# A change to a kernel

A Trainium2 kernel in raw Bass. Each change is traced through the code before it is run; then its result is given, and at the end why.

## The reference

~~~python
import numpy as np
import jax
import jax.numpy as jnp
def _softmax(x, axis=-1):
    return jax.nn.softmax(x, axis=axis)
def _gelu(x):
    return jax.nn.gelu(x, approximate=True)
def _silu(x):
    return jax.nn.silu(x)
def _sigmoid(x):
    return jax.nn.sigmoid(x)
def _layernorm(x, axis=-1, eps=1e-05):
    m = jnp.mean(x, axis=axis, keepdims=True)
    v = jnp.var(x, axis=axis, keepdims=True)
    return (x - m) / jnp.sqrt(v + eps)
def _scatter_add(tgt, idx, src, axis=0):
    return tgt.at[idx].add(src)
def _segment_sum(src, seg, n):
    return jax.ops.segment_sum(src, seg, n)
kernel_name = 'mk_flamingo_gated_d1_seqx_r4_f73c15'
def setup_inputs(seed: int=0):
    np.random.seed(seed)
    _w = jnp.asarray
    def _rec_inputs():
        import jax
        import jax.numpy as jnp
        _rk = jax.random.key(seed)
        x = -0.000125 + 0.9999 * jax.random.normal(jax.random.fold_in(_rk, 1), (64, 128, 256), jnp.float32)
        _lenS = 128 - jax.random.randint(jax.random.fold_in(_rk, 7), (64,), 0, max(1, 128 // 4) + 1, jnp.int32)
        _lenS2 = 128 - jax.random.randint(jax.random.fold_in(_rk, 8), (64,), 0, max(1, 128 // 4) + 1, jnp.int32)
        _ctx_768P = jax.random.normal(jax.random.fold_in(_rk, 11), (64, 16, 192), jnp.float32)
        _ctx_768c = jax.random.dirichlet(jax.random.fold_in(_rk, 511), 0.3 * jnp.ones((16,), jnp.float32), (64, 128))
        _ctx_768t = jnp.einsum('bsk,bkd->bsd', _ctx_768c, _ctx_768P)
        _ctx_768t = _ctx_768t * jax.lax.rsqrt(jnp.mean(jnp.square(_ctx_768t)) + 1e-12) * 0.953939
        ctx_768 = 0.00272024 + 0.999456 * (_ctx_768t + 0.3 * jax.random.normal(jax.random.fold_in(_rk, 611), (64, 128, 192), jnp.float32))
        _g = jax.random.normal(jax.random.fold_in(_rk, 9001), (2, 1), jnp.float32)
        _g = jnp.sign(_g) * jnp.maximum(jnp.abs(_g), 1.0) + (_g == 0) * 1.0
        g_xattn = _g[0]
        g_ffn = _g[1]
        return (x, ctx_768, g_xattn, g_ffn)
    x, ctx_768, g_xattn, g_ffn = _rec_inputs()
    def _L0_xattn_setup():
        import jax, jax.numpy as jnp
        import numpy as np
        N_HEADS = 16
        DIM_EMBED = 256
        DIM_CROSS = 192
        DIM_HEAD = DIM_EMBED // N_HEADS
        key = jax.random.key(seed)
        ks = jax.random.split(key, 10)
        B, Sq, Sk = (8, 1024, 77)
        s_e = 1.0 / np.sqrt(DIM_EMBED)
        s_c = 1.0 / np.sqrt(DIM_CROSS)
        return {'x': jax.random.normal(ks[0], (B, Sq, DIM_EMBED), jnp.float32), 'y': jax.random.normal(ks[1], (B, Sk, DIM_CROSS), jnp.float32), 'wq': jax.random.normal(ks[2], (DIM_EMBED, DIM_EMBED), jnp.float32) * s_e, 'bq': jax.random.normal(ks[3], (DIM_EMBED,), jnp.float32) * 0.01, 'wk': jax.random.normal(ks[4], (DIM_CROSS, DIM_EMBED), jnp.float32) * s_c, 'bk': jax.random.normal(ks[5], (DIM_EMBED,), jnp.float32) * 0.01, 'wv': jax.random.normal(ks[6], (DIM_CROSS, DIM_EMBED), jnp.float32) * s_c, 'bv': jax.random.normal(ks[7], (DIM_EMBED,), jnp.float32) * 0.01, 'wo': jax.random.normal(ks[8], (DIM_EMBED, DIM_EMBED), jnp.float32) * s_e, 'bo': jax.random.normal(ks[9], (DIM_EMBED,), jnp.float32) * 0.01}
    _L0_xattn_all = _L0_xattn_setup()
    _L0_xattn_in = {k: v for k, v in _L0_xattn_all.items() if k in ('wq', 'bq', 'wk', 'bk', 'wv', 'bv', 'wo', 'bo')}
    del _L0_xattn_all
    def _L0_ffn_setup():
        import jax, jax.numpy as jnp
        import numpy as np
        B, K, D = (128, 32, 256)
        E = 32
        H = int(D * 0.25)
        def _rsqrt_uniform(key, shape, d):
            bound = d ** (-0.5)
            return jax.random.uniform(key, shape, jnp.float32, -bound, bound)
        key = jax.random.key(seed)
        ks = jax.random.split(key, 7)
        return {'x': jax.random.normal(ks[0], (B, K, D), jnp.float32), 'router_w': _rsqrt_uniform(ks[1], (E, D), D), 'router_b': _rsqrt_uniform(ks[2], (E,), D), 'weights1': _rsqrt_uniform(ks[3], (E, D, H), H), 'bias1': _rsqrt_uniform(ks[4], (E, H), H), 'weights2': _rsqrt_uniform(ks[5], (E, H, D), D), 'bias2': _rsqrt_uniform(ks[6], (E, D), D)}
    _L0_ffn_all = _L0_ffn_setup()
    _L0_ffn_in = {k: v for k, v in _L0_ffn_all.items() if k in ('router_w', 'router_b', 'weights1', 'bias1', 'weights2', 'bias2')}
    del _L0_ffn_all
    return {'x': x, 'ctx_768': ctx_768, 'g_xattn': g_xattn, 'g_ffn': g_ffn, 'L0_xattn_wq': _L0_xattn_in['wq'], 'L0_xattn_bq': _L0_xattn_in['bq'], 'L0_xattn_wk': _L0_xattn_in['wk'], 'L0_xattn_bk': _L0_xattn_in['bk'], 'L0_xattn_wv': _L0_xattn_in['wv'], 'L0_xattn_bv': _L0_xattn_in['bv'], 'L0_xattn_wo': _L0_xattn_in['wo'], 'L0_xattn_bo': _L0_xattn_in['bo'], 'L0_ffn_router_w': _L0_ffn_in['router_w'], 'L0_ffn_router_b': _L0_ffn_in['router_b'], 'L0_ffn_weights1': _L0_ffn_in['weights1'], 'L0_ffn_bias1': _L0_ffn_in['bias1'], 'L0_ffn_weights2': _L0_ffn_in['weights2'], 'L0_ffn_bias2': _L0_ffn_in['bias2']}
def reference(x, ctx_768, g_xattn, g_ffn, L0_xattn_wq, L0_xattn_bq, L0_xattn_wk, L0_xattn_bk, L0_xattn_wv, L0_xattn_bv, L0_xattn_wo, L0_xattn_bo, L0_ffn_router_w, L0_ffn_router_b, L0_ffn_weights1, L0_ffn_bias1, L0_ffn_weights2, L0_ffn_bias2):
    import jax
    import jax.numpy as jnp
    def _L0_xattn_ref(x, y, wq, bq, wk, bk, wv, bv, wo, bo):
        import jax, jax.numpy as jnp
        import numpy as np
        N_HEADS = 16
        DIM_EMBED = 256
        DIM_CROSS = 192
        DIM_HEAD = DIM_EMBED // N_HEADS
        B, Sq, E = x.shape
        H, D = (N_HEADS, DIM_HEAD)
        q = (x @ wq + bq).reshape(B, Sq, H, D).transpose(0, 2, 1, 3)
        k = (y @ wk + bk).reshape(B, -1, H, D).transpose(0, 2, 1, 3)
        v = (y @ wv + bv).reshape(B, -1, H, D).transpose(0, 2, 1, 3)
        scores = jnp.einsum('bhqd,bhkd->bhqk', q, k) / jnp.sqrt(jnp.asarray(D, x.dtype))
        attn = jax.nn.softmax(scores, axis=-1)
        out = jnp.einsum('bhqk,bhkd->bhqd', attn, v)
        out = out.transpose(0, 2, 1, 3).reshape(B, Sq, E)
        return out @ wo + bo
    def _L0_ffn_ref(x, router_w, router_b, weights1, bias1, weights2, bias2):
        import jax, jax.numpy as jnp
        import numpy as np
        B, K, D = (128, 32, 256)
        E = 32
        H = int(D * 0.25)
        def _rsqrt_uniform(key, shape, d):
            bound = d ** (-0.5)
            return jax.random.uniform(key, shape, jnp.float32, -bound, bound)
        b, k, d = x.shape
        x_flat = x.reshape(-1, d)
        n = x_flat.shape[0]
        logits = x_flat @ router_w.T + router_b
        routed_idx = jnp.argmax(logits, axis=-1)
        def expert_mlp(w1, b1, w2, b2):
            h = jax.nn.relu(x_flat @ w1 + b1)
            return jax.nn.relu(h @ w2 + b2)
        y_all = jax.vmap(expert_mlp)(weights1, bias1, weights2, bias2)
        out_flat = y_all[routed_idx, jnp.arange(n)]
        return out_flat.reshape(b, k, d)
    x = x + jnp.tanh(g_xattn[0]) * _L0_xattn_ref(_layernorm(x, axis=-1), ctx_768, L0_xattn_wq, L0_xattn_bq, L0_xattn_wk, L0_xattn_bk, L0_xattn_wv, L0_xattn_bv, L0_xattn_wo, L0_xattn_bo)
    x = x + jnp.tanh(g_ffn[0]) * _L0_ffn_ref(_layernorm(x, axis=-1), L0_ffn_router_w, L0_ffn_router_b, L0_ffn_weights1, L0_ffn_bias1, L0_ffn_weights2, L0_ffn_bias2)
    return x
_drawn_inputs = setup_inputs
def setup_inputs(seed=0):
    import zlib
    import numpy as np
    out = dict(_drawn_inputs(seed))
    spreads = {}
    factors = {'L0_xattn_bq': 21.483,
     'L0_xattn_bk': 64.0,
     'L0_xattn_bv': 3.998,
     'L0_xattn_bo': 4.152,
     'L0_ffn_bias1': 6.562}
    for name, (base, spread) in spreads.items():
        noise = np.random.default_rng([zlib.crc32(name.encode()), seed]).standard_normal(out[name].shape)
        drawn = base * np.exp(spread * noise) if base else spread * noise
        out[name] = jnp.asarray(drawn.astype(out[name].dtype))
    for name, factor in factors.items():
        out[name] = (out[name] * factor).astype(out[name].dtype)
    return out
~~~

## The kernel

This version passes the check below. Parts that the changes do not touch are left out, as marked.

~~~python
import concourse.bass as bass
from concourse import mybir
from concourse.alu_op_type import AluOpType as ALU
from contextlib import ExitStack
F32, F16, BF16 = mybir.dt.float32, mybir.dt.float16, mybir.dt.bfloat16
U32, I32 = mybir.dt.uint32, mybir.dt.int32
ACT = mybir.ActivationFunctionType
X = mybir.AxisListType.X
P = 128
BATCHES, D, DC = 64, 256, 192
HEADS, DH = 16, 16
E, H = 32, 64
GB = 4
GROUPS = BATCHES // GB
GT = GB * P
TOKENS = BATCHES * P
KT = D // P
HP = HEADS // 2
STACK = 3 * DH
CHUNKS = 16
CH = 4
NPT = 3
LAG = 2
VW = DH + 2
WS = 8.0
MS = 64.0
EPS = 1e-5
ROW = D + 4
REGION = TOKENS + 2 * P
PADS = (E // 2) * REGION
ROWS = PADS + P
TILES_PAD = P
TILES = TOKENS // P + E
PACK = 4
NG = 8
BODY = 24
NOBODY = 1 << 20
PADS_AT = 8
SLICE = E // GROUPS
class Group:
    def __init__(self, off):
        self.off = off
        self.par, self.tri = off % 2, off % 3
    def plus(self, d):
        return Group(self.off + d)
    def real(self):
        return 0 <= self.off < GROUPS
    def count(self, per, k=0):
        return self.off * per + k
    def halved(self, per, k=0):
        return (self.off // 2) * per + k
    def thirds(self, per, k=0):
        return (self.off // 3) * per + k
def wait(eng, sem, value):
    if isinstance(value, int) and value <= 0:
        return
    eng.wait_ge(sem, value)
def build(nc, x, ctx_t, g2, wq, bq, wk, bk, wv, bv, wo, bo, rw, rb, w1, b1, w2, b2, out):
    es = ExitStack()
    with es:
        def sb(name, shape, dt=F32):
            return es.enter_context(nc.sbuf_tensor(name, shape, dt))
        def pb(name):
            return es.enter_context(nc.psum_tensor(name, [P, 512], F32))
        def sem(name):
            return es.enter_context(nc.semaphore(name))
        q_image = nc.dram_tensor("q_image", [2, KT, 2, DH, HP, GT], F16, kind="Internal").ap()
        k_image = nc.dram_tensor("k_image", [2, KT, 2, DH, HP, GT], F16, kind="Internal").ap()
        rows = nc.dram_tensor("expert_rows", [ROWS, ROW], F32, kind="Internal").ap()
        ident = sb("ident", [P, P])
        tri = sb("tri", [P, P], BF16)
# ... lines 72 to 74 left out
        half = sb("half", [P, GB])
# ... lines 76 to 104 left out
        ve1 = sb("ve1", [P, GB])
        rs1 = sb("rs1", [P, GB])
        nm1 = sb("nm1", [P, GB])
        xn = sb("xn", [P, GB, D])
        xt = sb("xt", [P, 2, KT, GT], F16)
        qs = sb("qs", [P, 2, KT, GT], F16)
        ks = sb("ks", [P, 2, KT, GT], F16)
        qstk = sb("qstk", [P, 3, HP, GT], F16)
        kstk = sb("kstk", [P, 3, HP, GT], F16)
        v = sb("v", [P, 3, GB * HEADS * VW])
        mx = sb("mx", [P, GB, HEADS])
        mrow = sb("mrow", [HEADS, GT], F16)
        pt = sb("pt", [P, NPT, CH * P])
        ot = sb("ot", [P, GB, 512])
        rec = sb("rec", [P, GB, HEADS])
        an = ot[:, :, 0:D]
        at = xt
        x2t = xt
        x2 = sb("x2", [P, 2, GB, ROW])
# ... lines 124 to 168 left out
        ido = posn[:].rearrange("p b e -> p (b e)")[:, 0:NG].bitcast(U32)
        yo = [buf[:, b, :] for buf in (xin, xn) for b in range(GB)]
        gn = yin_flat[:, 0:2 * D].rearrange("p (g n) -> p g n", g=2)
        hr = yin_flat[:, 2 * D:2 * D + 2 * P].rearrange("p (g n) -> p g n", g=2)
        b2s = qstk[0:2, 0:2, :, :].rearrange("p a b n -> p (a b n)")
        gx = qs[:].rearrange("p a k t -> p (a k t)")[:, 0:4 * KT * P].rearrange("p (g a k t) -> p g a k t", g=2, a=2, k=KT)
        hs = ks[:].rearrange("p a k t -> p (a k t)")[:, 0:2 * P].rearrange("p (g t) -> p g t", g=2)
        S = [pb("S0"), pb("S1")]
        ST = [pb("ST0"), pb("ST1")]
        AV = [pb("AV0"), pb("AV1")]
        M = [pb("M0"), pb("M1")]
        names = """consts w_in w_in2 w_raw8 w_hi w_lo g_in tanh_done bias_in bv_wide bvwo_ready
        gb_a gb_done row_in pool_set av_set b2_hi b2_lo b2_rows
        ln1_st ln1_mv ln1_sm xn_done y_hi y_t xt_ready xt_hi xt_lo q_ready q_hi q_lo k_ready k_hi k_lo
        v_ready v_done
        s_ready s_max mt_ready m_done st_ready exp_done av_ready av_out o_ready nrm_r nrm_done at_ready
        at_hi at_lo xb_done y_ready x2_done ln2_st ln2_mv ln2_sm xn2_done x2t_ready x2t_hi x2t_lo
        lg_ready lg_done route hot_done rk_ready rk_read rk_link pos_done ids_done
        ew_r8 ew_hi ew_lo
        t_link p_rows t_cols t_tr t_rows
        f_norm f_t f_hi f_lo f_h f_hs f_hr f_hlo f_y f_yr f_out f_carry""".split()
        s_ = {n: sem(n) for n in names}
# ... lines 191 to 199 left out
        pad_out = sem("pad_out")
        pads_done = [sem(f"pads_done{n}") for n in range(E // PADS_AT)]
        t_in = [sem(f"t_in{n}") for n in range(NG)]
        t_out = [sem(f"t_out{n}") for n in range(NG)]
        XN_AT = {0: 0, 1: 1}
        Q_AT = {4: 0, 5: 1}
        K_AT = {7: 0, 8: 1}
        ROUTE_AT = 3
        RANKS_AT = 11
        X2_AT = {12: 1, 14: 0}
        block = es.enter_context(nc.Block())
        def schedule(step):
            for n in range(-4, GROUPS + 2):
                step(Group(n))
        def load_row(eng, row, first, n, top):
            return nc.values_load_multi_w_load_instructions(trow[0:1, row, bass.ds(first, n)], engines=[eng.engine],
                                                            min_val=0, max_val=top)[1]
        def tiles_schedule(eng, fstep, lead, experts=(), scale=1):
            words, held = {}, {}
            def tiles(t):
                def get(d):
                    j = t + d
                    if not 0 <= j < TILES:
                        return None
                    if d in experts and j not in held:
                        held[j] = eng.snap(((words[j // PACK] >> (5 * (j % PACK))) & (E - 1)) * scale)
                    return (j, j % NG, j // NG, held.get(j))
                return get
# ... lines 228 to 232 left out
        def _(sp):
            sp.dma_start(wraw[:, 0:2, :], wq.rearrange("(t p) n -> p t n", p=P)).then_inc(s_["w_in"], 16)
            sp.dma_start(wraw[:, 2:4, :], wk.rearrange("(t p) n -> p t n", p=P)).then_inc(s_["w_in"], 16)
            def load_x(a):
                if not a.real():
                    return
                wait(sp, s_["xn_done"], a.count(1))
                sp.dma_start(xin[:, :, :],
                             x[a.count(GB):a.count(GB, GB), :, :].rearrange("b p n -> p b n")).then_inc(x_in[a.par], 16)
                wait(sp, s_["y_hi"], a.count(3))
                sp.dma_start(yin[:, :, :],
                             ctx_t[:, a.count(GT):a.count(GT, GT)].rearrange("(t p) n -> p t n", p=P)).then_inc(y_in[a.par], 16)
# ... lines 245 to 249 left out
            sp.dma_start(bo_b[:, :], bo.partition_broadcast(P)).then_inc(s_["bias_in"], 16)
            sp.dma_start(b1c[:, :], b1).then_inc(s_["bias_in"], 16)
            sp.dma_start(b2raw[:, :], b2).then_inc(s_["bias_in"], 16)
            sp.dma_start(rw_raw[:, :, :], rw.rearrange("(t p) n -> p t n", p=P)).then_inc(s_["bias_in"], 16)
            sp.dma_start(rb_b[:, :], rb.partition_broadcast(P)).then_inc(s_["bias_in"], 16)
            sp.dma_start(wraw2[:, 0:2, :], wv.rearrange("(t p) n -> p t n", p=P)).then_inc(s_["w_in2"], 16)
            sp.dma_start(wraw2[:, 2:4, :], wo.rearrange("(t p) n -> p t n", p=P)).then_inc(s_["w_in2"], 16)
            sp.wait_ge(s_["pool_set"], 1)
            sp.dma_start(rows[PADS:PADS + P, :], pad[:, :]).then_inc(pad_out, 16)
            for buf in range(3):
                for t in range(KT):
                    sp.dma_start(kstk[64 * t + STACK:64 * t + STACK + 1, buf, :, :],
                                 ms_row[:].unsqueeze(1).to_broadcast([1, HP, GT])).then_inc(s_["row_in"], 16)
            sp.wait_ge(s_["row_in"], 16 * 6)
            def send_max(n1):
                if n1.real():
                    wait(sp, s_["m_done"], n1.count(1, 1))
                    for half in range(2):
                        sp.dma_start(qstk[64 * half + STACK:64 * half + STACK + 1, n1.tri, :, :],
                                     mrow[HP * half:HP * half + HP, :]).then_inc(m_in[n1.par], 16)
            def step(s):
                a, n1, g = s.plus(3), s.plus(1), s
                if s.off > -4:
                    load_x(s.plus(4))
                if a.real():
                    for t in range(KT):
                        wait(sp, s_["q_hi"], a.count(2, t + 1))
                        sp.dma_start(q_image[a.par, t, 1].rearrange("d j n -> j d n"), qs[:, 0, t, :]
                                     ).then_inc(q_out, 16)
                    for t in range(KT):
                        wait(sp, s_["q_lo"], a.count(2, t + 1))
                        sp.dma_start(q_image[a.par, t, 0].rearrange("d j n -> j d n"), qs[:, 1, t, :]
                                     ).then_inc(q_out, 16)
                    for t in range(KT):
                        wait(sp, s_["k_hi"], a.count(2, t + 1))
                        sp.dma_start(k_image[a.par, t, 0].rearrange("d j n -> j d n"), ks[:, 0, t, :]
                                     ).then_inc(k_out, 16)
                    for t in range(KT):
                        wait(sp, s_["k_lo"], a.count(2, t + 1))
                        sp.dma_start(k_image[a.par, t, 1].rearrange("d j n -> j d n"), ks[:, 1, t, :]
                                     ).then_inc(k_out, 16)
                    wait(sp, s_["ew_r8"], a.count(2))
                    wait(sp, s_["ew_lo"], a.count(2))
                    sp.dma_start(w1r[:, :], w1[:, a.count(SLICE * KT * H):a.count(SLICE * KT * H, SLICE * KT * H)]).then_inc(ew_in, 16)
                    sp.dma_start(w2r[:, :], w2[:, a.count(SLICE * D):a.count(SLICE * D, SLICE * D)]).then_inc(ew_in, 16)
                send_max(n1)
                if a.real():
                    def stack(dst, src, first):
                        for t in range(KT):
                            rows_of = 64 * t
                            sp.dma_start(dst[rows_of:rows_of + DH], src[t, first]).then_inc(stk[a.tri], 16)
                            sp.dma_start(dst[rows_of + DH:rows_of + 3 * DH], src[t].rearrange("a d j n -> (a d) j n")
                                         ).then_inc(stk[a.tri], 16)
                    if g.real():
                        wait(sp, s_["st_ready"], g.count(CHUNKS, CHUNKS))
                    wait(sp, q_out, a.count(64, 64))
                    stack(qstk[:, a.tri, :, :], q_image[a.par], 1)
                    wait(sp, k_out, a.count(64, 64))
                    stack(kstk[:, a.tri, :, :], k_image[a.par], 0)
                if n1.real():
                    wait(sp, s_["x2_done"], n1.count(2))
                    sp.dma_start(xres[:, :, :],
                                 x[n1.count(GB):n1.count(GB, GB), :, :].rearrange("b p n -> p b n")).then_inc(xr_in[n1.par], 16)
            schedule(step)
            sp.wait_ge(s_["b2_lo"], 1)
            sp.wait_ge(s_["st_ready"], CHUNKS * GROUPS)
            for n in range(2):
                sp.dma_start(b2s[n:n + 1, :], b2hl[:, n, :]).then_inc(s_["b2_rows"], 16)
            def pad_rows(k):
                for e in range(PADS_AT * k, PADS_AT * k + PADS_AT, PADS_AT // 2):
                    ends = nc.values_load_multi_w_load_instructions(prow[0:1, e:e + PADS_AT // 2], engines=[sp.engine],
                                                                    min_val=0, max_val=PADS)[1]
                    for r in ends:
                        sp.dma_start(rows[bass.ds(r, P), :], pad[:, :]).then_inc(pads_done[k], 16)
            def pads_landed(k):
                sp.wait_ge(pads_done[k], 16 * PADS_AT)
            sp.wait_ge(s_["p_rows"], 1)
            sp.wait_ge(pad_out, 16)
            pad_rows(0)
            sp.wait_ge(s_["t_rows"], 1)
            wait(sp, scat[0], 16 * GB * GROUPS // 2)
            wait(sp, scat[1], 16 * GB * GROUPS // 2)
            pads_landed(0)
            def tile(n, lap, r):
                wait(sp, s_["f_out"], lap * NG + (n + 1 - NG))
                sp.dma_start(gt[:, n, :], rows[bass.ds(r, P), :]).then_inc(t_in[n], 16)
            def tiles_of(lap):
                for m in range(0, NG, NG // 2):
                    first = load_row(sp, 1, lap * NG + m, NG // 2, PADS)
                    for n in range(NG // 2):
                        tile(m + n, lap, first[n])
            tiles_of(0)
            for k in range(1, E // PADS_AT):
                pad_rows(k)
            for lap in range(1, E // NG):
                pads_landed(lap)
                tiles_of(lap)
            with sp.Fori(E // NG, TILES // NG) as it:
                tiles_of(it)
            for n in range(NG):
                wait(sp, t_out[n], 16 * TILES // NG)
        @block.gpsimd
        def _(pool):
            g_ = nc.gpsimd
            def carry(site):
                return g_.tensor_tensor(carry_p[:, site:site + 1], zero_e[:, 0:1], zero_e[:, 0:1], ALU.add)
            g_.memset(ident[:], 0.0)
            g_.memset(tri[:], 1.0)
            g_.memset(ones[:], 1.0)
            g_.memset(ones16[:], 1.0)
            g_.memset(half[:], -0.5)
            g_.memset(zero_e[:], 0.0)
            g_.memset(eps_c[:], EPS)
# ... lines 363 to 365 left out
            g_.memset(hots[:], 0.0)
            g_.iota(rank_e[:], pattern=[[-1, E]], base=E, channel_multiplier=0, allow_small_or_imprecise_dtypes=True)
            g_.iota(iota_e[:], pattern=[[1, E]], base=0, channel_multiplier=0, allow_small_or_imprecise_dtypes=True)
            g_.iota(jcol[:], pattern=[[0, 1]], base=0, channel_multiplier=1, allow_small_or_imprecise_dtypes=True)
            g_.iota(ids[:], pattern=[[P, GB]], base=-GT, channel_multiplier=1)
            g_.iota(base_e[:].rearrange("p (i o) -> p i o", o=2), pattern=[[REGION, E // 2], [REGION - 1, 2]],
                    base=0, channel_multiplier=0, allow_small_or_imprecise_dtypes=True)
            g_.iota(sign_e[:].rearrange("p (i o) -> p i o", o=2), pattern=[[0, E // 2], [-2, 2]],
                    base=1, channel_multiplier=0, allow_small_or_imprecise_dtypes=True)
            g_.memset(ms_row[:], MS)
            for n in range(PACK):
                g_.memset(places[:, :, n:n + 1], float(E ** n))
            g_.memset(v[:], 1.0)
            g_.memset(x2[:, :, :, D + 3:D + 4], 0.0)
            g_.memset(pad[:], 0.0).then_inc(s_["consts"], 1)
            pool.wait_ge(s_["consts"], 1)
            g_.memset(pad[:, D + 2:D + 3].bitcast(U32), NOBODY)
            g_.tensor_copy(run[:], base_e[:])
            g_.affine_select(out=tri[:], in_=tri[:], compare_op=ALU.is_gt, fill=0.0, base=0,
                             pattern=[[1, P]], channel_multiplier=-1)
            g_.affine_select(out=ident[:], in_=ident[:], compare_op=ALU.not_equal, fill=1.0, base=0,
                             pattern=[[1, P]], channel_multiplier=-1).then_inc(s_["pool_set"], 1)
            pool.wait_ge(s_["pool_set"], 1)
            def norm_scale(mv, st, ve, rs, nm, shift, k0):
                link = s_[st]
                g_.tensor_tensor(ve, mv[:, :, 1], eps_c[:], ALU.add).then_inc(link, 1)
                wait(pool, link, k0(1))
                g_.tensor_tensor(rs, ve, half[:], ALU.pow).then_inc(link, 1)
                wait(pool, link, k0(2))
                g_.tensor_tensor(nm, mv[:, :, 0], rs, ALU.mult).then_inc(link, 1)
                wait(pool, link, k0(3))
                g_.tensor_tensor(shift, nm, minus[:], ALU.mult).then_inc(link, 1)
                wait(pool, link, k0(4))
            def step(s):
# ... lines 400 to 438 left out
                if g.real():
                    wait(pool, xr_in[g.par], g.halved(16, 16))
                    if g.off == 0:
                        pool.wait_ge(s_["gb_done"], 1)
                    g_.tensor_tensor(xres[:, :, :], xres[:, :, :],
                                     gbias[:].unsqueeze(1).to_broadcast([P, GB, D]), ALU.add).then_inc(s_["xb_done"], 1)
# ... lines 445 to 459 left out
            schedule(step)
            def two_tiles(n, lap):
                wait(pool, s_["f_carry"], lap * (NG // 2) + (n // 2 + 1))
                wait(pool, s_["f_out"], lap * NG + (n + 2))
                carry(6).then_inc(s_["f_carry"], 1)
                for m in (n, n + 1):
                    g_.indirect_dma_start(out=out, out_offset=bass.IndirectOffsetOnAxis(ap=ido[:, m:m + 1], axis=0),
                                          in_=yo[m], in_offset=None, bounds_check=TOKENS - 1, oob_is_err=False
                                          ).then_inc(t_out[m], 16)
# ... lines 469 to 473 left out
        def _(act):
            a_ = nc.scalar
            def scaled(raw):
                for t in range(2):
                    a_.activation(raw[:, t, :], raw[:, t, :], ACT.Copy, scale=WS).then_inc(s_["w_raw8"], 1)
# ... lines 479 to 490 left out
            act.wait_ge(s_["w_hi"], 5)
            a_.copy(b2hl[:, 0, :], b2raw[:]).then_inc(s_["b2_hi"], 1)
            a_.copy(rw_s[:, 0, :, :], rw_raw[:]).then_inc(s_["b2_hi"], 1)
            a_.copy(bvb[:], bvc[:].unsqueeze(2).to_broadcast([P, KT, P])).then_inc(s_["bv_wide"], 1)
            act.wait_ge(s_["w_in2"], 32)
# ... lines 496 to 505 left out
            def exp_chunk(g, c):
                act.wait_ge(s_["st_ready"], g.count(CHUNKS, c + 1))
                wait(act, s_["av_ready"], g.count(CHUNKS, c + 1 - NPT))
                a_.activation(pt[:, c % NPT, :], ST[c % 2][:], ACT.Exp,
                              scale=0.25 / (WS * WS)).then_inc(s_["exp_done"], 1)
            def attn_out(g, b):
                act.wait_ge(s_["av_ready"], g.count(CHUNKS, 4 * b + 4))
                wait(act, s_["at_ready"], g.count(2))
                a_.copy(ot[:, b, :], AV[b % 2][:]).then_inc(s_["av_out"], 1)
            def max_row(n1):
                act.wait_ge(s_["mt_ready"], n1.count(1, 1))
                prev = n1.plus(-1)
                if prev.real():
                    wait(act, m_in[prev.par], prev.halved(32, 32))
                a_.activation(mrow[:, :], M[1][0:HEADS, :], ACT.Copy, scale=-1.0 / MS).then_inc(s_["m_done"], 1)
            def expert_raw(a):
                act.wait_ge(ew_in, a.count(32, 32))
                a_.activation(w1r[:], w1r[:], ACT.Copy, scale=WS).then_inc(s_["ew_r8"], 1)
                a_.activation(w2r[:], w2r[:], ACT.Copy, scale=WS).then_inc(s_["ew_r8"], 1)
            def expert_hi(a):
                act.wait_ge(s_["ew_r8"], a.count(2, 2))
                a_.copy(w1s[:, 0, a.count(SLICE * KT * P):a.count(SLICE * KT * P, SLICE * KT * P)].rearrange("p (c u n) -> p c u n", u=2, n=H),
                        w1r[:].rearrange("p (c n) -> p c n", n=H).unsqueeze(2).to_broadcast([P, SLICE * KT, 2, H])
                        ).then_inc(s_["ew_hi"], 1)
                a_.copy(w2s[:, 0, a.count(SLICE * D):a.count(SLICE * D, SLICE * D)], w2r[:]).then_inc(s_["ew_hi"], 1)
            def xt_hi(a, t):
                act.wait_ge(s_["xt_ready"], a.count(2, t + 1))
                wait(act, s_["y_ready"], a.count(2, -6))
                a_.copy(xt[:, 0, t, :], M[t][:]).then_inc(s_["xt_hi"], 1)
            def q_hi(a, t):
                act.wait_ge(s_["q_ready"], a.count(2, t + 1))
                wait(act, q_out, a.count(64))
                a_.activation(qs[:, 0, t, :], M[t][:], ACT.Identity, bias=bqk8[:, 0, t:t + 1]).then_inc(s_["q_hi"], 1)
            def k_hi(a, t):
                act.wait_ge(s_["k_ready"], a.count(2, t + 1))
                wait(act, k_out, a.count(64))
                a_.activation(ks[:, 0, t, :], M[t][:], ACT.Identity, bias=bqk8[:, 1, t:t + 1]).then_inc(s_["k_hi"], 1)
            def x2_whole(a, f, n, t):
                act.wait_ge(s_["x2t_ready"], f.count(2, n + 1))
                act.wait_ge(s_["y_ready"], f.count(2, 2))
                if a.real():
                    act.wait_ge(s_["q_ready"], a.count(2, 2))
                a_.copy(x2t[:, 0, t, :], M[t][:]).then_inc(s_["x2t_hi"], 1)
            def step(s):
                a, n1, g, f = s.plus(3), s.plus(1), s, s.plus(-1)
                for c in range(CHUNKS):
                    if g.real():
                        exp_chunk(g, c)
                        if c % 4 == 2 and c > 4:
                            attn_out(g, c // 4 - 1)
                    if a.real() and c in XN_AT:
                        xt_hi(a, XN_AT[c])
                    if a.real() and c in Q_AT:
                        q_hi(a, Q_AT[c])
                    if a.real() and c in K_AT:
                        k_hi(a, K_AT[c])
                    if f.real() and c in X2_AT:
                        x2_whole(a, f, 1 - X2_AT[c], X2_AT[c])
                if g.real():
                    attn_out(g, 3)
                if n1.real():
                    max_row(n1)
                if g.real():
                    if a.real():
                        act.wait_ge(s_["q_ready"], a.count(2, 2))
                    if f.real():
                        act.wait_ge(s_["lg_ready"], f.count(1, 1))
                    for t in range(KT):
                        act.wait_ge(s_["at_ready"], g.count(2, t + 1))
                        a_.copy(at[:, 0, t, :], S[t][:]).then_inc(s_["at_hi"], 1)
                if a.real():
                    for t in range(2):
                        act.wait_ge(s_["v_ready"], a.count(2, t + 1))
                        wait(act, s_["av_ready"], a.count(CHUNKS, -2 * CHUNKS))
                        heads = 2 * HEADS * VW
                        vv = v[:, a.tri, t * heads:t * heads + heads].rearrange("p (h d) -> p h d", d=VW)[:, :, 0:DH]
                        a_.activation(vv, ST[t][:].rearrange("p (h d) -> p h d", d=DH), ACT.Copy,
                                      scale=1.0 / WS).then_inc(s_["v_done"], 1)
                if a.real():
                    expert_raw(a)
                    expert_hi(a)
            schedule(step)
            act.wait_ge(s_["t_rows"], 1)
            def moved_hi(t):
                j, n, lap, e = t
                act.wait_ge(s_["f_t"], j + 1)
                wait(act, s_["f_h"], j + (-1))
                a_.copy(gx[:, n % 2, 0, :, :], S[n % 2][:, 0:D].rearrange("p (k t) -> p k t", k=KT)).then_inc(s_["f_hi"], 1)
            def hidden(t):
                j, n, lap, e = t
                act.wait_ge(s_["f_h"], j + 1)
                wait(act, s_["f_y"], j + (-1))
                a_.activation(hs[:, n % 2, :], ST[n % 2][:, 0:P], ACT.Relu, bias=b1c[:, bass.ds(e, 1)],
                              scale=1.0 / WS).then_inc(s_["f_hs"], 1)
                a_.activation(hr[H:P, n % 2, :], ST[n % 2][H:P, 0:P], ACT.Relu, bias=b1c[H:P, bass.ds(e, 1)],
                              scale=1.0 / WS).then_inc(s_["f_hr"], 1)
            def relu_out(t):
                j, n, lap, e = t
                act.wait_ge(s_["f_y"], j + 1)
                wait(act, s_["f_out"], j + (-1))
                a_.activation(yr[:, n % 2, :], AV[n % 2][:, 0:D], ACT.Relu, scale=1.0 / WS).then_inc(s_["f_yr"], 1)
            def fstep(at_):
                for d, stage in ((0, moved_hi), (-2, hidden), (-4, relu_out)):
                    t = at_(d)
                    if t is not None:
                        stage(t)
            tiles_schedule(act, fstep, lead=0, experts=(-2,))
        @block.vector
        def _(dve):
            v_ = nc.vector
            def carry(site):
                v_.tensor_copy(carry_v[:, site:site + 1], tg[:, 0:1])
            v_.memset(AV[0][:], 0.0)
            v_.memset(AV[1][:], 0.0).then_inc(s_["av_set"], 1)
            dve.wait_ge(s_["w_hi"], 2)
            v_.tensor_tensor(wq_s[:, 1, :, :], wraw[:, 0:2, :], wq_s[:, 0, :, :], ALU.subtract).then_inc(s_["w_lo"], 1)
            v_.tensor_tensor(wk_s[:, 1, :, :], wraw[:, 2:4, :], wk_s[:, 0, :, :], ALU.subtract).then_inc(s_["w_lo"], 1)
            dve.wait_ge(s_["b2_hi"], 2)
            v_.tensor_tensor(b2hl[:, 1, :], b2raw[:], b2hl[:, 0, :], ALU.subtract).then_inc(s_["b2_lo"], 1)
            v_.tensor_tensor(rw_s[:, 1, :, :], rw_raw[:], rw_s[:, 0, :, :], ALU.subtract).then_inc(s_["w_lo"], 1)
            dve.wait_ge(s_["w_hi"], 6)
            v_.tensor_tensor(wv_s[:, 1, :, :], wraw2[:, 0:2, :], wv_s[:, 0, :, :], ALU.subtract).then_inc(s_["w_lo"], 1)
            dve.wait_ge(s_["bvwo_ready"], 1)
            v_.tensor_tensor(gbias[:], AV[0][:, 0:D], bo_b[:], ALU.add).then_inc(s_["gb_a"], 1)
            dve.wait_ge(s_["gb_a"], 1)
            dve.wait_ge(s_["tanh_done"], 1)
            v_.tensor_scalar(gbias[:], gbias[:], tg[:, 0:1], None, ALU.mult).then_inc(s_["gb_done"], 1)
            dve.wait_ge(s_["w_hi"], 7)
            v_.tensor_tensor(wo_s[:, 1, :, :], wraw2[:, 2:4, :], wo_s[:, 0, :, :], ALU.subtract).then_inc(s_["w_lo"], 1)
            dve.wait_ge(s_["pool_set"], 1)
            def x_stats(b):
                v_.bn_stats(st1[:, b, :], xin[:, b, :]).then_inc(s_["ln1_st"], 1)
            def stats_2(st, mv, st_sem, mv_sem, g, k):
                wait(dve, s_[st_sem], g.count(GB, GB))
                carry(2 * k + g.par)
                for b in range(GB):
                    v_.bn_aggr(mv[:, b, :], st[:, b, :]).then_inc(s_[mv_sem], 1)
            def max_chunk(n1, c):
                dve.wait_ge(s_["s_ready"], n1.count(CHUNKS, c + 1))
                if c == 0:
                    wait(dve, s_["mt_ready"], n1.count(1))
                b, cc = c // 4, c % 4
                v_.reduce_max(mx[:, b, CH * cc:CH * cc + CH], S[(c + 1) % 2][:].rearrange("p (h t) -> p h t", h=CH), X
                              ).then_inc(s_["s_max"], 1)
            def rank_post(r, n):
# ... lines 651 to 668 left out
            def lo_part(dst, src, hi, ready, n, done, bias=None):
                dve.wait_ge(s_[ready], n)
                if bias is None:
                    v_.tensor_tensor(dst, src, hi, ALU.subtract).then_inc(s_[done], 1)
                else:
                    v_.scalar_tensor_tensor(out=dst, in0=src, scalar=bias, in1=hi, op0=ALU.add,
                                            op1=ALU.subtract).then_inc(s_[done], 1)
            def logits(f):
                dve.wait_ge(s_["lg_ready"], f.count(1, 1))
                v_.scalar_tensor_tensor(out=lg[:], in0=M[0][:, 0:GB * E].rearrange("p (b e) -> p b e", b=GB), scalar=1.0 / WS,
                                        in1=rb_b[:].unsqueeze(1).to_broadcast([P, GB, E]), op0=ALU.mult, op1=ALU.add
                                        ).then_inc(s_["lg_done"], 1)
# ... lines 681 to 766 left out
            def then(ins):
                n[0] += 1
                ins.then_inc(link, 1)
                dve.wait_ge(link, n[0])
            def floored(dst, src, add):
                then(v_.tensor_scalar(dst, src, float(add), 1.0 / P, ALU.add, ALU.mult))
                then(v_.tensor_scalar(dst, dst, -0.498, 8388608.0, ALU.add, ALU.add))
                then(v_.tensor_scalar(dst, dst, 8388608.0, 1.0, ALU.subtract, ALU.max))
# ... lines 775 to 805 left out
            def normed(t):
                j, n, lap, e = t
                dve.wait_ge(t_in[n], lap * 16 + 16)
                wait(dve, s_["f_t"], j + (-1))
                v_.tensor_scalar(gn[:, n % 2, :], gt[:, n, 0:D], gt[:, n, D:D + 1], gt[:, n, D + 1:D + 2],
                                 ALU.mult, ALU.add).then_inc(s_["f_norm"], 1)
            def moved_lo(t):
                j, n, lap, e = t
                dve.wait_ge(s_["f_hi"], j + 1)
                v_.tensor_tensor(gx[:, n % 2, 1, :, :], S[n % 2][:, 0:D].rearrange("p (k t) -> p k t", k=KT),
                                 gx[:, n % 2, 0, :, :], ALU.subtract).then_inc(s_["f_lo"], 1)
            def hidden_lo(t):
                j, n, lap, e = t
                dve.wait_ge(s_["f_hr"], j + 1)
                v_.tensor_tensor(hs[H:P, n % 2, :], hr[H:P, n % 2, :], hs[H:P, n % 2, :], ALU.subtract
                                 ).then_inc(s_["f_hlo"], 1)
            def finish(t):
                j, n, lap, e = t
                dve.wait_ge(s_["f_yr"], j + 1)
                wait(dve, t_out[n], lap * 16)
                v_.scalar_tensor_tensor(out=yo[n], in0=yr[:, n % 2, :], scalar=tg[:, 1:2], in1=gt[:, n, 0:D],
                                        op0=ALU.mult, op1=ALU.add)
                v_.tensor_copy(ido[:, n:n + 1], gt[:, n, D + 2:D + 3].bitcast(U32)).then_inc(s_["f_out"], 1)
            def fstep(at_):
                for d, stage in ((1, normed), (0, moved_lo), (-2, hidden_lo), (-4, finish)):
                    t = at_(d)
                    if t is not None:
                        stage(t)
            tiles_schedule(dve, fstep, lead=1)
        @block.tensor
        def _(pe):
            t_ = nc.tensor
            pe.wait_ge(s_["av_set"], 1)
            pe.wait_ge(s_["bv_wide"], 1)
            pe.wait_ge(s_["w_in2"], 32)
            for t in range(KT):
                last = t_.matmul(AV[0][:, 0:D], bvb[:, t, :], wraw2[:, 2 + t, :], start=(t == 0), stop=(t == KT - 1))
            last.then_inc(s_["bvwo_ready"], 1)
            pe.wait_ge(s_["pool_set"], 1)
            pe.wait_ge(s_["w_lo"], 5)
            def scores_wait(n1, c):
                if c == 0:
                    pe.wait_ge(stk[n1.tri], n1.thirds(128, 128))
                    wait(pe, s_["at_lo"], n1.count(2, -2))
                if c >= 2:
                    pe.wait_ge(s_["s_max"], n1.count(CHUNKS, c - 1))
            def scores_t_wait(g, c):
                if c == 0:
                    pe.wait_ge(m_in[g.par], g.halved(32, 32))
                    nv = g.plus(2)
                    pe.wait_ge(s_["v_done"], nv.count(2, 2) if nv.real() else 2 * GROUPS)
                if c >= 2:
                    pe.wait_ge(s_["exp_done"], g.count(CHUNKS, c - 1))
            def score_pairs(n1, g, c):
                b = c // 4
                tok = slice(b * P, (b + 1) * P)
                cs, ct = c % 4, (c % 4) ^ 2
                if n1.real():
                    scores_wait(n1, c)
                if g.real():
                    scores_t_wait(g, c)
                for i in range(CH):
                    cols = slice(i * P, (i + 1) * P)
                    if n1.real():
                        row, hp = 64 * (cs // 2), CH * (cs % 2) + i
                        last = t_.matmul(S[(c + 1) % 2][:, cols], qstk[row:row + STACK, n1.tri, hp, tok],
                                         kstk[row:row + STACK, n1.tri, hp, tok], start=True, stop=True)
                        if i == CH - 1:
                            last.then_inc(s_["s_ready"], 1)
                    if g.real():
                        row, hp = 64 * (ct // 2), CH * (ct % 2) + i
                        last = t_.matmul(ST[c % 2][:, cols], kstk[row:row + STACK + 1, g.tri, hp, tok],
                                         qstk[row:row + STACK + 1, g.tri, hp, tok], start=True, stop=True)
                        if i == CH - 1:
                            last.then_inc(s_["st_ready"], 1)
            def times_v(g, c):
                b, cc = c // 4, (c % 4) ^ 2
                pe.wait_ge(s_["exp_done"], g.count(CHUNKS, c + 1))
                if c % 4 == 0:
                    if b >= 2:
                        pe.wait_ge(s_["av_out"], g.count(4, b - 1))
                    else:
                        wait(pe, s_["nrm_done"], g.count(4))
                for i in range(CH):
                    h = (b * HEADS + CH * cc + i) * VW
                    last = t_.matmul(AV[b % 2][32 * i:32 * i + VW, cc * P:(cc + 1) * P], v[:, g.tri, h:h + VW],
                                     pt[:, c % NPT, i * P:(i + 1) * P], start=True, stop=True)
                last.then_inc(s_["av_ready"], 1)
            def max_t(n1, a, f):
                pe.wait_ge(s_["s_max"], n1.count(CHUNKS, CHUNKS))
                if f.real():
                    pe.wait_ge(s_["x2t_lo"], f.count(2, 1))
                elif a.real():
                    pe.wait_ge(s_["k_lo"], a.count(2, 2))
                for b in range(GB):
                    last = t_.transpose(M[1][0:HEADS, b * P:(b + 1) * P], mx[:, b, :], ident[:])
                last.then_inc(s_["mt_ready"], 1)
            def normed_t(a, n1, f, t):
                if t == 0:
                    pe.wait_ge(s_["xn_done"], a.count(1, 1))
                wait(pe, s_["k_lo"], a.count(2, t - 1) if a.off > 0 else 0)
                if f.real():
                    pe.wait_ge(s_["x2_done"], f.count(2, t + 1))
                if t == 1 and n1.plus(-1).real():
                    wait(pe, s_["m_done"], n1.count(1))
                for b in range(GB):
                    last = t_.transpose(M[t][:, b * P:(b + 1) * P], xn[:, b, t * P:(t + 1) * P], ident[:])
                last.then_inc(s_["xt_ready"], 1)
            def queries(a, m):
                pe.wait_ge(s_["xt_lo"], a.count(2, 2))
                split_matmul(M[m][:], [(wq_s[:, i, t, m * P:(m + 1) * P], xt[:, j, t, :])
                                       for t in range(KT) for i, j in THREE]).then_inc(s_["q_ready"], 1)
            def keys(a, m):
                if m == 0:
                    pe.wait_ge(s_["y_hi"], a.count(3, 3))
                pe.wait_ge(s_["q_lo"], a.count(2, m + 1))
                col = slice(m * P, (m + 1) * P)
                split_matmul(M[m][:], [(wk_s[:, i, t, col], ys[:, j, :]) for i, t, j in
                                       ((0, 0, 0), (1, 0, 0), (0, 0, 1), (0, 1, 2), (1, 1, 2))]
                             ).then_inc(s_["k_ready"], 1)
            def x2_t(a, f, r, t):
                if t == 1:
                    pe.wait_ge(s_["xn2_done"], f.count(1, 1))
                if a.real():
                    pe.wait_ge(s_["k_lo"], a.count(2, t + 1))
                else:
                    pe.wait_ge(s_["x2_done"], f.count(2, t + 1))
                if t == 0 and r.real():
                    pe.wait_ge(s_["rk_read"], r.count(1, 1))
                for b in range(GB):
                    last = t_.transpose(M[t][:, b * P:(b + 1) * P], xn2[:, b, t * P:(t + 1) * P], ident[:])
                last.then_inc(s_["x2t_ready"], 1)
# ... lines 938 to 951 left out
            def min_groups(g, per):
                return g.count(per, per) if g.real() else per * GROUPS
            def split_matmul(bank, pairs):
                for n, (w, m) in enumerate(pairs):
                    last = t_.matmul(bank, w, m, start=(n == 0), stop=(n == len(pairs) - 1))
                return last
            THREE = ((0, 0), (1, 0), (0, 1))
# ... lines 959 to 975 left out
                def heads_back(b):
                    pe.wait_ge(s_["av_out"], g.count(4, b + 1))
                    bank = (S[0], S[1], AV[0], AV[1])[b]
                    for cc in range(4):
                        last = t_.transpose(bank[:, cc * P:(cc + 1) * P], ot[:, b, cc * P:(cc + 1) * P], ident[:])
                    last.then_inc(s_["o_ready"], 1)
                def values(b):
                    tok = slice(b * P, (b + 1) * P)
                    last = split_matmul(ST[b // 2][:, (b % 2) * D:(b % 2) * D + D],
                                        [(ys[:, j, tok], wv_s[:, i, t, :]) for i, t, j in
                                         ((0, 0, 0), (1, 0, 0), (0, 0, 1), (0, 1, 2), (1, 1, 2))])
                    if b % 2:
                        last.then_inc(s_["v_ready"], 1)
# ... lines 989 to 1045 left out
            pe.wait_ge(s_["ew_hi"], 2 * GROUPS)
            pe.wait_ge(s_["b2_rows"], 32)
            def moved(t):
                j, n, lap, e = t
                pe.wait_ge(s_["f_norm"], j + 1)
                wait(pe, s_["f_lo"], j + (-1))
                for k in range(KT):
                    last = t_.transpose(S[n % 2][:, k * P:(k + 1) * P], gn[:, n % 2, k * P:(k + 1) * P], ident[:])
                last.then_inc(s_["f_t"], 1)
            def hidden(t):
                j, n, lap, e = t
                pe.wait_ge(s_["f_lo"], j + 1)
                wait(pe, s_["f_hr"], j + (-1))
                split_matmul(ST[n % 2][:, 0:P],
                             [(w1s[:, i, bass.ds(e + k * P, P)], gx[:, n % 2, m, k, :])
                              for k in range(KT) for i, m in THREE]).then_inc(s_["f_h"], 1)
            def output(t):
                j, n, lap, e = t
                pe.wait_ge(s_["f_hlo"], j + 1)
                wait(pe, s_["f_yr"], j + (-1))
                cols = bass.ds(e, D)
                bank = AV[n % 2][:, 0:D]
                t_.matmul(bank, ones16[:], b2s[:, cols], start=True, stop=False)
                t_.matmul(bank, hs[:, n % 2, :], w2s[:, 0, cols], start=False, stop=False)
                t_.matmul(bank, hs[:, n % 2, :], w2s[:, 1, cols], start=False, stop=True).then_inc(s_["f_y"], 1)
            def fstep(at_):
                t0, t1, t3 = at_(0), at_(-1), at_(-3)
                if t0 is not None:
                    moved(t0)
                if t1 is not None:
                    hidden(t1)
                if t3 is not None:
                    output(t3)
            tiles_schedule(pe, fstep, lead=0, experts=(-1, -3), scale=D)
def kernel(x, ctx_768, g_xattn, g_ffn, L0_xattn_wq, L0_xattn_bq, L0_xattn_wk, L0_xattn_bk, L0_xattn_wv, L0_xattn_bv,
# ... lines 1081 to 1085 left out
    def arr(a):
        return np.ascontiguousarray(np.asarray(a))
    def tail_twice(a):
        a = np.asarray(a)
        return np.ascontiguousarray(np.concatenate([a, a[P:DC]], axis=0))
    def twice(a):
        return np.concatenate([a, a], axis=0)
# ... lines 1093 to 1114 left out
    args = [nc.dram_tensor(name, a.shape, mybir.dt.from_np(a.dtype), kind="ExternalInput").ap() for name, a in arrays.items()]
    out = nc.dram_tensor("out", (TOKENS, D), F32, kind="ExternalOutput").ap()
# ... lines 1117 to 1120 left out
~~~

## The check

Each version is built for the chip and then run in the instruction-level simulator with its race detector on. The run must end, and the outputs must be finite and agree with the reference within bounds. A version can fail by a data race, a semaphore race, a deadlock, NaN or inf, wrong values, a read of memory that it has not written, or a refusal by the build. The simulator fills memory that was never written with NaN and refuses most reads of bytes that still belong to an earlier tile. The race detector takes semaphore waits and drains, with what follows from them, as order. Queue order serves between TensorE's matmuls and transposes, except in the row-tile case below; on another engine it does not order a compute instruction's write after an earlier compute instruction's read, whatever the distance. It also counts as data races, when nothing orders them, two engines on one PSUM bank and 32-partition quadrant, reads included; two matmuls from different row tiles of one tiling mode into one bank and quadrant; and two Pool instructions in which different Q7 cores both read or both write the same 16 partitions, the cores being counted from each operand's start partition. A wait on an engine's compute instruction covers its earlier compute instructions. Most reads of SBUF or PSUM bytes last written under another tensor's name are refused, padding included.

## Change 1, to the kernel above

~~~diff
--- before.py
+++ after.py
@@ -325,11 +325,9 @@
                 sp.wait_ge(pads_done[k], 16 * PADS_AT)
             sp.wait_ge(s_["p_rows"], 1)
             sp.wait_ge(pad_out, 16)
-            pad_rows(0)
             sp.wait_ge(s_["t_rows"], 1)
             wait(sp, scat[0], 16 * GB * GROUPS // 2)
             wait(sp, scat[1], 16 * GB * GROUPS // 2)
-            pads_landed(0)
             def tile(n, lap, r):
                 wait(sp, s_["f_out"], lap * NG + (n + 1 - NG))
                 sp.dma_start(gt[:, n, :], rows[bass.ds(r, P), :]).then_inc(t_in[n], 16)
@@ -339,10 +337,7 @@
                     for n in range(NG // 2):
                         tile(m + n, lap, first[n])
             tiles_of(0)
-            for k in range(1, E // PADS_AT):
-                pad_rows(k)
             for lap in range(1, E // NG):
-                pads_landed(lap)
                 tiles_of(lap)
             with sp.Fori(E // NG, TILES // NG) as it:
                 tiles_of(it)
~~~

### Trace

1. The diff, hunk by hunk.
 - Hunk 1 removes `pad_rows(0)` and `pads_landed(0)` before the first tile loads. It touches `prow`, DRAM `rows`, `pad` and semaphore `pads_done[0]`.
 - Hunk 2 removes `pad_rows(k)` for k = 1..3 and `pads_landed(lap)` for lap = 1..3. It touches the same buffers and `pads_done[1..3]`. `PADS_AT` is 8 and `E // PADS_AT` is 4.

2. Waits left behind. `pads_done` is incremented only in `pad_rows` and waited only in `pads_landed`, among printed lines. Both functions remain defined and uncalled. No printed wait needs those increments, so no hang arises from them. `wait(sp, s_["p_rows"], 1)` stays and its producer is on another engine.

3. What the removed writes did. `rows` is an Internal DRAM tensor of ROWS = PADS + P rows. REGION = 8192 + 256 = 8448 and PADS = 16 * 8448 = 135168. One write survives: `rows[PADS:PADS + P, :]` from `pad`, counted in `pad_out`. The removed code wrote 128 pad rows at each of 32 addresses held in `prow`, one per expert. `prow` is computed in omitted lines, but its bound `max_val=PADS` and the write `rows[bass.ds(r, P), :]` show a start row of a 128-row block inside the regions.

4. Where token rows land. `base_e` pattern `[[REGION, E // 2], [REGION - 1, 2]]` gives expert 2i base 8448*i and expert 2i+1 base 8448*i + 8447. `sign_e` is +1 for even and -1 for odd. So a pair shares one region, growing from both ends. Total tokens are 8192, and 256 spare rows per region leave 128 for each of the two experts' tail pads. Scatter writes exactly the routed tokens, by `scat` counts of 16*GB*GROUPS/2 per parity: 64 scatters in all, 128 rows each, 8192 rows.

5. What the tile loads read. `sp.dma_start(gt[:, n, :], rows[bass.ds(r, P), :])` always reads 128 full rows. TILES = 64 + 32 = 96, which is the bound for per-expert rounding up. An expert with 200 tokens takes two tiles, 256 rows, of which 56 hold no token. Are those 56 rows written by anything else? Printed lines that write `rows` are the pad block at PADS and the removed pads; the scatter stands in left-out lines. The scatter covers only 8192 token rows. The 56 remain unwritten.

6. Could every expert's count be a multiple of 128? Routing is an argmax over 32 experts of random logits, so counts are arbitrary; all 32 divisible by 128 is not credible. Partial last tiles exist, and `floored` with its ceil-like arithmetic and a lower bound of 1.0 via `ALU.max` suggests each expert has at least one tile.

7. Is the unwritten row harmless because it would be dropped? In the passing code a pad row carries `NOBODY` = 1<<20 in column D+2, and the output scatter uses `bounds_check=TOKENS - 1, oob_is_err=False`. That drop depends on the ids read from the row. Without pads, the id column is NaN fill, whose bits as U32 are a large number, possibly also dropped. The data itself, however, passes through `normed`: `v_.tensor_scalar(gn[:, n % 2, :], gt[:, n, 0:D], gt[:, n, D:D + 1], ...)`. NaN tokens in `gn` are then transposed by the PE against `ident`. So NaN is read before any output.

8. Which failure is met first: the simulator fills unwritten memory with NaN, and the check names both a NaN on the way and a read of unwritten memory. The first touch is the DMA in `tile`, reading DRAM `rows`. A DMA copies bytes; the first computing instruction is `normed`, on the Vector engine. Is the DMA read itself refused? The check states that the simulator "fills memory that was never written with NaN" and refuses bytes belonging to an earlier tile or another tensor's name. `rows` is one name with no predecessor visible, so a refusal on tile ownership does not apply. The NaN then surfaces, either at the DMA or in `gn`.

9. Races: without the pads, order between tile loads and scatter still rests on the `scat` waits, and load order on `f_out`. Could the removed waits have ordered something else? `pads_landed` ordered only pad writes before reads, and those writes are gone. `pad_out` is still waited before the loads of unused tiles at PADS. No new race shows.

10. Build: unused nested functions and four unincremented semaphores cause no instruction. `prow` is merely written and unread.

11. Weighing: the certain fault is that partial tiles load rows of `rows` that nothing writes. Label G describes the cause, a read of never-written memory; E describes how it appears if the simulator reports by NaN. Since unwritten DRAM is NaN-filled and found through a finite check on the moved or computed value, E is forecast, with G close behind. Omitted lines (ranks, route) do not write the tail rows in any printed form.

Verdict before the run: it produces NaN or inf (chance of passing: 4 in 100).

### Result

The version produced NaN or inf.

~~~text
NonfiniteError: expert_rows has 17680 nan elements, 53.125%
~~~

## Trying a fix

Step 5 found this fault. In `expert_rows`, 17680 NaN elements at 260 per row are 68 rows, and 53.125% makes the load 128 rows. A repair must put `pad` contents under such rows before any scatter; filling all regions at start needs no `prow` addresses.

~~~diff
--- before.py
+++ after.py
@@ -257,4 +257,7 @@
             sp.wait_ge(s_["pool_set"], 1)
             sp.dma_start(rows[PADS:PADS + P, :], pad[:, :]).then_inc(pad_out, 16)
+            for i in range(E // 2):
+                sp.dma_start(rows[i * REGION:(i + 1) * REGION, :].rearrange("(n p) m -> p n m", p=P),
+                             pad[:].unsqueeze(1).to_broadcast([P, REGION // P, ROW])).then_inc(pad_out, 16)
             for buf in range(3):
                 for t in range(KT):
@@ -325,5 +328,5 @@
                 sp.wait_ge(pads_done[k], 16 * PADS_AT)
             sp.wait_ge(s_["p_rows"], 1)
-            sp.wait_ge(pad_out, 16)
+            sp.wait_ge(pad_out, 16 * (E // 2 + 1))
             sp.wait_ge(s_["t_rows"], 1)
             wait(sp, scat[0], 16 * GB * GROUPS // 2)
@@ -436,4 +439,5 @@
                     if g.off == 0:
                         pool.wait_ge(s_["gb_done"], 1)
+                        pool.wait_ge(pad_out, 16 * (E // 2 + 1))
                     g_.tensor_tensor(xres[:, :, :], xres[:, :, :],
                                      gbias[:].unsqueeze(1).to_broadcast([P, GB, D]), ALU.add).then_inc(s_["xb_done"], 1)
~~~

Sixteen fills of 66 blocks cover every region, and with the block at `PADS` they bring `pad_out` to 272. Pool waits for 272 at group 0, likely ahead of every left-out scatter, so token rows overwrite pads in order; the tile loads wait for it too. Each fill makes 8448 row runs, about 528 per DMA engine. The risks are a build limit on such a broadcast copy and an unseen use of `pad_out`. Chance of passing: 85 in 100.

The patched version passed the check.

The run confirms that prefilled regions cure the fault; the patched version was not run on a chip. The cause's "must put `pad` contents under such rows before any scatter" is too strong: the kernel issues `pad_rows(1)` to `pad_rows(3)` after its `scat` waits and passes. Pads written only to tail rows need to land before the loads that read them; the order before the scatters is needed here because the fills also cover the token rows. The patch guessed where the left-out scatters stand. It fills 135168 region rows instead of 4096, and holds group 0's Pool add of `gbias` for them, more order than a wait before the first scatter.

## Why change 1 failed

The deciding rule is the check's NaN fill of memory that was never written; the code shows who writes. Before the change `pad_rows` filled the tails and `pads_landed` ordered the fill before the loads. A chip would be exposed too, by the code: column D+2 of an unwritten row becomes the output index, and any stale value up to `TOKENS - 1` passes `bounds_check` and can overwrite a real output row (not run).

The trace in hindsight. Step 5 decided it, and its count holds: 200 tokens take 256 rows and leave 56 unwritten. Step 8 left open whether the NaN shows at the DMA's source or in `gn`; the run reported it in the DRAM tensor. Steps 3 and 4 rested on left-out lines for `prow` and the scatter, and step 6 inferred the partial tiles. The run fits a partial tile, while the left-out address arithmetic stays unseen. Step 9's remark about unused tiles reading at `PADS` is a guess still open; the patched version fills that block as well as the regions, so its pass does not settle it.

To carry over. When a change drops padding writes, compare the rows that fixed-size loads read with the rows that data-dependent writes cover, including the index column that later steers a scatter.
